# A change to a kernel

A Trainium2 kernel in raw Bass. Each change is traced through the code before it is run; then its result is given, and at the end why.

## The inputs

From the reference program:

~~~python
kernel_name = 'mk_gnn_resnorm_d2_gnn_r8_f70c3b'
~~~

The reference program's inputs, by name, type and shape:

~~~text
x: float32 [1250, 512]
src: int32 [21250]
dst: int32 [21250]
node_vec1: float32 [1250, 1]
L0_gnn_W1: float32 [512, 1024]
L0_gnn_b1: float32 [1024]
L0_gnn_W2: float32 [1024, 512]
L0_gnn_b2: float32 [512]
L0_gnn_eps: float32 [1]
L1_gnn_f_w1: float32 [64, 16]
L1_gnn_f_b1: float32 [16]
L1_gnn_f_w2: float32 [16, 16]
L1_gnn_f_b2: float32 [16]
L1_gnn_s1_w: float32 [4, 16, 512]
L1_gnn_s1_b: float32 [4, 512]
L1_gnn_b1_w: float32 [4, 16, 512]
L1_gnn_b1_b: float32 [4, 512]
L1_gnn_wq: float32 [4, 512, 512]
L1_gnn_bq: float32 [4, 512]
L1_gnn_wk: float32 [4, 512, 512]
L1_gnn_bk: float32 [4, 512]
L1_gnn_wv: float32 [4, 512, 512]
L1_gnn_bv: float32 [4, 512]
L1_gnn_wo: float32 [4, 512, 512]
L1_gnn_bo: float32 [4, 512]
L1_gnn_s2_w: float32 [4, 16, 512]
L1_gnn_s2_b: float32 [4, 512]
L1_gnn_b2_w: float32 [4, 16, 512]
L1_gnn_b2_b: float32 [4, 512]
L1_gnn_m_w1: float32 [4, 512, 512]
L1_gnn_m_b1: float32 [4, 512]
L1_gnn_m_w2: float32 [4, 512, 512]
L1_gnn_m_b2: float32 [4, 512]
~~~

## The kernel

This version passes the check below. Parts that the changes do not touch are left out, as marked.

~~~python
from contextlib import ExitStack
import numpy as np
import concourse.bass as bass
from concourse import mybir
ALU = mybir.AluOpType
ACT = mybir.ActivationFunctionType
AX = mybir.AxisListType
F32 = mybir.dt.float32
F32R = mybir.dt.float32r
BF16 = mybir.dt.bfloat16
F16 = mybir.dt.float16
I32 = mybir.dt.int32
P = 128
N = 1250
D = 512
# ... lines 16 to 19 left out
KD = D // P
NT = -(-N // P)
NP = NT * P
ET = 125
NE = E // ET
# ... lines 25 to 29 left out
BANK = 512
ROUND = 12582912.0
TWO_PI = (6.28125, 0.0019353071693331003, 1.0253131677018246e-11)
GROUPS = [(0, 512), (512, 512), (1024, N - 1024)]
# ... lines 34 to 56 left out
def turned_and_dense(product, dense, weights):
    jobs = []
    for i in range(NT + 1):
        mine = [(product, i, 0)] if i < NT else []
# ... lines 61 to 95 left out
    def __init__(self, jobs, before=None):
        self.jobs, self.products, self.before = jobs, [], before
        first = before.next_bank if before else 0
        self.made, self.act_out, self.dve_out, self.bank = {}, {}, {}, {}
        made, act, dve = before.end if before else (0, 0, 0)
        for kind, a, b in jobs:
# ... lines 102 to 123 left out
def gnn_kernel(nc, x_in, src, dst, noise, W1, b1, W2, b2, eps0, f_w1, f_b1, f_w2, f_b2, s1_w, s1_b,
# ... lines 125 to 159 left out
    x_first = nc.dram_tensor("x_first", (NT * P, D), F32, kind="Internal").ap()
    mask_dram = nc.dram_tensor("mask_dram", (NT, P, NP), F32, kind="Internal").ap()
    with ExitStack() as ctx:
        def sb(name, shape, dt=F32):
            return ctx.enter_context(nc.sbuf_tensor(name, shape, dt))
        def sem(name):
            return ctx.enter_context(nc.semaphore(name))
        ident_r = sb("ident", [P, P], F32R)
        ident = ident_r[:].bitcast(F32)
        freq = sb("freq", [32, 2])
        stat6 = sb("stat6", [P, NT, 6])
        mv = sb("mv", [P, NT, 2])
        rstd = sb("rstd", [P, NT])
        ve = sb("ve", [P, NT])
        half = sb("half", [P, 1])
        minus_one = sb("minus_one", [P, 1])
# ... lines 176 to 185 stand in the diff
        sb("slab", [P, sum(n for _, n in SLAB) // 4 + 8])
        offset = {}
        for name, size in SLAB:
            offset[name] = base
            base += size
# ... lines 191 to 197 stand in the diff
        v_low = at("x", 5120, "v_low", [P, NT, D], F32R)
        v_sum = at("x", 5120, "v_sum", [P, NT, D])
        yT = at("yp", 0, "yT", [P, 2, KD, NP], F32R)
        pT = at("yp", 0, "pT", [P, 2, NT + NT // 2, 2 * P], F32R)
        masks = [at("y", 0, "mask_y", [P, NP]), at("w", 0, "mask_w", [P, NP])] + [
            at("yp", 30720 + 5120 * n, f"mask_{n}", [P, NP]) for n in range(2)]
        q_parts = at("q_parts", 0, "q_parts", [P, 2, 2, 2 * P], F32R)
        w = at("w", 0, "w", [P, 2, 2, KD, D], F32R)
        w_raw = at("w", 0, "w_raw", [P, 2, 2, KD, D])
# ... lines 207 to 217 left out
        def turn_bank(half, R):
            return ps_flat[:, (3 + 2 * half) * BANK:(3 + 2 * half) * BANK + NT // 2 * P].rearrange("p (t r) -> p t r", r=P)[:, :, 0:R]
        def sums(gh, wd):
            return ps[:, 7, gh % 2 * 2 * P:gh % 2 * 2 * P + wd]
        def turned_places(gh, half):
# ... lines 223 to 230 stand in the diff
        phase = at("yp", 20480, "phase", [64, 2, N])
        xT = at("q", 0, "xT", [P, KD, N])
        x_high = at("w", 0, "x_high", [P, NT, D], F32R)
        x_low = at("x", 0, "x_low", [P, NT, D], F32R)
        mask_out = at("yp", 20480, "mask_out", [P, 2, NP])
        mask_log = at("yp", 30720, "mask_log", [P, 2, NP])
        hidden = at("kh", 0, "hidden", [P, H1 // P, N])
        w1_l0 = at("w", 20480, "w1_l0", [P, KD, H1])
        w2_l0 = at("w", 0, "w2_l0", [P, H1 // P, D])
        x1 = at("v", 0, "x1", [P, NT, D])
# ... lines 241 to 253 left out
        edge_of_i = at("yp", 24672, "edge_of_i", [NT, 2], I32)
        earlier = at("yp", 24704, "earlier", [NT, NT])
        rel = at("v", 0, "rel", [NT, 3, NE])
        emb = at("v", 0, "emb", [64, KD, N])
# ... lines 258 to 267 stand in the diff
        bounds_ready, bounds_turned = sem("bounds_ready"), sem("bounds_turned")
        dv = sem("dve_step")
        hot_ready, hot_used = sem("hot_ready"), sem("hot_used")
        gap_ready, dst_hot_ready, minus_dst_ready = sem("dst_gap_ready"), sem("dst_hot_ready"), sem("minus_dst_ready")
        counts_out = sem("counts_out")
        cond_dve, cond_act = sem("cond_dve"), sem("cond_act")
        made = sem("product_made")
        act_out, dve_out = sem("copied_by_scalar"), sem("copied_by_vector")
        stat_s, mv_ready, rstd_ready, ve_s, biased = (
            sem("stats_made"), sem("mean_var_ready"), sem("rstd_ready"), sem("ve"), sem("bias_added"))
        x_high_done, x_split, x_whole = sem("x_high"), sem("x_split"), sem("x_whole_again")
# ... lines 279 to 285 stand in the diff
        bv_in, bo_in, mb2_in = sem("bv_in"), sem("bo_in"), sem("m_b2_in")
        film_hi, film_ready = sem("film_high"), sem("film_ready")
        q_high, q_ready = sem("q_high"), sem("q_ready")
        o_high, o_ready = sem("o_high"), sem("o_ready")
        h_high, h_ready = sem("h_high"), sem("h_ready")
        scored, masked, negm_s, exp_done = sem("scored"), sem("masked"), sem("neg_max"), sem("exp_done")
        den_s, rec_ready, rec_turned, scaled = sem("denominator"), sem("reciprocal"), sem("reciprocal_turned"), sem("head_scaled")
        rec_clear = sem("reciprocals_cleared")
        rec_saved = [sem(f"reciprocal_saved_{n}") for n in range(2)]
        rep_in = [sem(f"reciprocal_spread_{n}") for n in range(4)]
        v_high, v_ready = sem("v_high"), sem("v_ready")
        x_spilled, x_back = sem("x_spilled"), [sem(f"x_back_{t}") for t in range(NT)]
        turned, p_high, p_ready, summed, head_out = sem("turned"), sem("weights_high"), sem("weights_ready"), sem("summed"), sem("head_out")
        x1_saved, x1_in, x1_late, added, y_out, out_s = sem("x1_saved"), sem("x1_in"), sem("x1_late"), sem("x1_added"), sem("y_out"), sem("out_written")
        passed = sem("passed_waits")
# ... lines 301 to 305 left out
        def all_edge_tiles(engine):
            found = []
            for j in range(0, NT, 4):
                n = min(4, NT - j)
                _, packed = nc.values_load_multi_w_load_instructions(table[0:1, j:j + n], engines=(engine,), min_val=0,
# ... lines 311 to 316 stand in the diff
            before = eng.snap(packed >> 14).with_bounds(min_val=0, max_val=NT * (NE // HOT + 1))
            return first, quads, before
        @block.sync
        def _(sp):
            for a, ind in enumerate((src, dst)):
                r = ind.rearrange("(t e) -> t e", e=ET)
                sp.dma_start(idx_rows[:, 2 * a, :], r[0:P]).then_inc(idx_in, 16)
                sp.dma_start(idx_rows[0:NE - P, 2 * a + 1, :], r[P:NE]).then_inc(idx_in, 16)
# ... lines 325 to 333 stand in the diff
            sp.dma_start(row_bias[:, 2, :], b2.rearrange("(o n) -> o n", o=1).broadcast_to([P, D])).then_inc(b2_in, 16)
            def load_col(n, b, i, s_):
                sp.dma_start(col_bias[:, n, :], b[i].rearrange("(m p) -> p m", p=P),
                             allow_slow_non_contiguous=True).then_inc(s_, 16)
            def load_row(n, b, i, s_):
# ... lines 339 to 347 stand in the diff
            load_col(0, bq, 0, bqk_in)
            load_col(1, bk, 0, bqk_in)
# ... lines 350 to 355 stand in the diff
            for n in range(2):
                sp.wait_ge(mask_saved[n], 16 * NT // 2)
            sp.dma_start(phase[0:32, 0, :], noise.rearrange("n o -> o n").broadcast_to([32, N])).then_inc(noise_in, 16)
            sp.wait_ge(padded, 2)
# ... lines 360 to 392 left out
            def spread_reciprocals(gh, i):
                wd = rows(2 * (gh // H)) + rows(2 * (gh // H) + 1)
                sp.wait_ge(rec_saved[gh % 2], (i * (GH // 2) + gh // 2 + 1) * 32)
                sp.dma_start(rep[:, gh % 4, 0:wd], rec_dram[gh % 4:gh % 4 + 1, 0:wd].broadcast_to([P, wd])).then_inc(rep_in[gh % 4], 16)
            def block_loads(c, more):
                i = c.block
                sp.wait_ge(film_ready, 2 * i + 1)
# ... lines 400 to 423 left out
                if more:
# ... lines 425 to 430 left out
                    sp.wait_ge(film_ready, 2 * i + 2)
# ... lines 432 to 460 left out
        def _(pool):
            nc.gpsimd.memset(ident[:], 0.0).then_inc(consts, 1)
            nc.gpsimd.memset(half[:], -0.5).then_inc(consts, 1)
# ... lines 464 to 466 left out
            nc.gpsimd.affine_select(out=ident_r[:], in_=ident[:], compare_op=ALU.not_equal, fill=1.0, base=0,
                                    pattern=[[-1, P]], channel_multiplier=1).then_inc(consts, 1)
            nc.gpsimd.iota(iota_n[:], [[1, NP]], base=0, channel_multiplier=0,
                           allow_small_or_imprecise_dtypes=True).then_inc(consts, 1)
            nc.gpsimd.iota(tl_i32[:], [[1, NE]], base=0, channel_multiplier=0).then_inc(consts, 1)
            nc.gpsimd.iota(edge_of_i[:], [[P, 2]], base=0, channel_multiplier=P).then_inc(consts, 1)
            nc.gpsimd.memset(earlier[:], 1.0).then_inc(consts, 1)
            pool.wait_ge(consts, CONSTS - 3)
            nc.gpsimd.affine_select(out=earlier[:], in_=earlier[:], compare_op=ALU.is_gt, fill=0.0, base=0,
                                    pattern=[[1, NT]], channel_multiplier=-1).then_inc(consts, 1)
            nc.gpsimd.memset(minus_one[:], -1.0).then_inc(consts, 1)
            nc.gpsimd.iota(freq[:, 0:1].bitcast(I32), [[0, 1]], base=1, channel_multiplier=1).then_inc(consts, 1)
            def rstd_of(t, n):
                R = rows(t)
                pool.wait_ge(mv_ready, n + 1)
                pool.sem_inc(passed)
                nc.gpsimd.tensor_scalar(ve[0:R, t:t + 1], mv[0:R, t, 1:2], EPS, None, ALU.add).then_inc(ve_s, 1)
# ... lines 484 to 500 stand in the diff
            for t in range(NT):
                xt = x[0:rows(t), t, :]
                nc.gpsimd.tensor_tensor(xt, x_low[0:rows(t), t, :].bitcast(F32), x_high[0:rows(t), t, :].bitcast(F32),
# ... lines 504 to 515 left out
            def add_bias(t, jl, c, row):
                R = rows(t)
                pool.wait_ge(dve_out, c.dve + jl.dve_out["FS", t, 0])
                nc.gpsimd.tensor_tensor(x[0:R, t, :], x[0:R, t, :], row_bias[0:R, row, :], ALU.add).then_inc(biased, 1)
# ... lines 520 to 523 left out
            def q_part(gh, i):
# ... lines 525 to 527 left out
                nc.gpsimd.tensor_tensor(q_parts[:, gh % 2, 1, 0:wd], q[:, h, g * 2 * P:g * 2 * P + wd],
                                        q_parts[:, gh % 2, 0, 0:wd].bitcast(F32), ALU.subtract).then_inc(q_ready, 1)
            def reciprocal(u, i):
# ... lines 531 to 533 left out
                pool.sem_inc(passed)
# ... lines 535 to 538 left out
            def scale_head_output(gh, i):
# ... lines 540 to 544 left out
                nc.gpsimd.tensor_tensor(outputs, outputs, rep[:, gh % 4, 0:wd], ALU.mult).then_inc(scaled, 1)
            def split_head_outputs(t, i):
                tile = slice(t * P, t * P + rows(t))
                pool.wait_ge(o_high, i * NT + t + 1)
                nc.gpsimd.tensor_tensor(kh[:, 1, :, tile], q[:, :, tile], kh[:, 0, :, tile].bitcast(F32),
                                        ALU.subtract).then_inc(o_ready, 1)
            def pool_block(c, more):
# ... lines 552 to 554 left out
                pool.sem_inc(passed)
# ... lines 556 to 608 left out
        def _(act):
# ... lines 610 to 648 left out
            for kind, a, b in l0.jobs:
# ... lines 650 to 661 left out
                c0, cn = GROUPS[b]
# ... lines 663 to 667 left out
            def q_part(gh, i, queries_out=None):
# ... lines 669 to 674 left out
                nc.scalar.copy(q_parts[:, gh % 2, 0, 0:wd], q[:, h, g * 2 * P:g * 2 * P + wd]).then_inc(q_high, 1)
# ... lines 676 to 679 left out
            def exp(u, i):
# ... lines 681 to 685 left out
                act.sem_inc(passed)
# ... lines 687 to 689 left out
            def products(jl, c, norm):
                for kind, a, b in jl.jobs:
# ... lines 692 to 706 left out
                    elif kind in ON_SCALAR:
                        act.wait_ge(made, c.made + jl.made[kind, a, b])
                        bank = ps[:, jl.bank[kind, a, b], :]
                        if kind == "T":
                            R = rows(a)
                            nc.scalar.copy(yT[:, 0, :, a * P:a * P + R],
                                           bank.rearrange("p (k r) -> p k r", r=P)[:, :, 0:R]).then_inc(act_out, 1)
                        elif kind == "K":
                            c0, cn = GROUPS[b]
# ... lines 716 to 719 left out
                        else:
                            c0, cn = GROUPS[b]
# ... lines 722 to 729 left out
                            nc.scalar.copy(kh[:, 0, a, c0:c0 + cn], relu_out[:, n % 2, 0:cn]).then_inc(h_high, 1)
            def attention(c):
                i = c.block
                for u, (g, h, k) in enumerate(UNITS):
# ... lines 734 to 742 left out
                    for half in range(2):
                        nc.scalar.copy(pT[:, 0, turned_places(gh, half), k * P:k * P + R], turn_bank(half, R)).then_inc(p_high, 1)
# ... lines 745 to 759 left out
        def _(dve):
            step = [0]
            def chain(ins):
                step[0] += 1
# ... lines 764 to 769 stand in the diff
                nc.vector.tensor_copy(idx_f[0:NE - P, 2 * a + 1, :], idx_rows[0:NE - P, 2 * a + 1, :]).then_inc(tiles_s, 1)
            dve.wait_ge(tiles_s, 4)
            for a, R in ((0, P), (1, NE - P)):
                chain(nc.vector.tensor_reduce(spans[0:R, 2 * a:2 * a + 1], idx_f[0:R, 2 + a, :], AX.X, ALU.min))
                chain(nc.vector.tensor_reduce(spans[0:R, 2 * a + 1:2 * a + 2], idx_f[0:R, 2 + a, :], AX.X, ALU.max))
                for n in (2 * a, 2 * a + 1):
                    nc.vector.tensor_copy(span[0:R, n, :], spans[0:R, n:n + 1].broadcast_to([R, NT])).then_inc(tiles_s, 1)
# ... lines 777 to 782 left out
            nc.vector.tensor_scalar(minus_dst[:], edge[:, 1, :], -1.0, None, ALU.mult).then_inc(minus_dst_ready, 1)
            chain(nc.vector.tensor_copy(tl_iota[:], tl_i32[:]))
            chain(nc.vector.tensor_copy(edge_of[:], edge_of_i[:]))
            dve.wait_ge(tiles_s, 12)
            nc.vector.tensor_scalar(rel[:, 0, :], tl[:, 1, :], edge_of[:, 0:1], None, ALU.is_ge)
            chain(nc.vector.tensor_scalar(rel[:, 1, :], tl[:, 0, :], edge_of[:, 1:2], None, ALU.is_lt))
            chain(nc.vector.tensor_tensor(rel[:, 0], rel[:, 0], rel[:, 1], ALU.mult))
            chain(nc.vector.scalar_tensor_tensor(rel[:, 2], rel[:, 0], -1024.0, tl_iota[:], ALU.mult, ALU.add))
            chain(nc.vector.scalar_tensor_tensor(rel[:, 1], tl_iota[:], 1.0, rel[:, 0], ALU.add, ALU.mult))
            first_tile, beyond, some = bounds[:, 0:1], bounds[:, 1:2], bounds[:, 2:3]
            chain(nc.vector.tensor_reduce(beyond, rel[:, 1], AX.X, ALU.max))
            chain(nc.vector.tensor_reduce(first_tile, rel[:, 2], AX.X, ALU.min))
            chain(nc.vector.tensor_scalar(some, first_tile, 0.0, 1024.0, ALU.is_lt, ALU.mult))
            chain(nc.vector.tensor_tensor(first_tile, first_tile, some, ALU.add))
            chain(nc.vector.tensor_scalar(beyond, beyond, 1.0, None, ALU.max))
            chain(nc.vector.scalar_tensor_tensor(first_tile, beyond, -1.0, first_tile, ALU.add, ALU.min))
            chain(nc.vector.tensor_tensor(beyond, beyond, first_tile, ALU.subtract))
            chain(nc.vector.tensor_scalar(beyond, beyond, 0.25, 0.375, ALU.mult, ALU.add))
            nc.vector.tensor_scalar(beyond, beyond, ROUND, ROUND, ALU.add, ALU.subtract).then_inc(bounds_ready, 1)
            dve.wait_ge(bounds_turned, 1)
            chain(nc.vector.tensor_copy(parts[:], ps[0:1, 7, 0:3 * NT].rearrange("p (a j) -> p a j", j=NT)))
            chain(nc.vector.scalar_tensor_tensor(parts[:, 0, :], parts[:, 1, :], float(QUADS_AT), parts[:, 0, :], ALU.mult, ALU.add))
# ... lines 805 to 811 stand in the diff
            def hots(j, t, n):
                for m in range(HOT):
                    dve.wait_ge(hot_used, n + m + 1)
                    src_hot = nc.vector.tensor_scalar(hot[0:ET, m, 0:NP], iota_n[0:ET],
                                                      edge[:, 0, bass.ds(t + m, 1)], None, ALU.is_equal)
                    if m < HOT - 2:
                        nc.vector.tensor_scalar(hot[0:ET, m, NP:NP + P], iota_n[0:ET, j * P:(j + 1) * P],
                                                edge[:, 1, bass.ds(t + m, 1)], None, ALU.is_equal).then_inc(hot_ready, 1)
                    else:
                        src_hot.then_inc(hot_ready, 1)
            for j, packed in enumerate(all_edge_tiles(mybir.EngineType.DVE)):
# ... lines 823 to 827 left out
            for t in range(NT):
                R = rows(t)
                nc.vector.tensor_tensor(x_low[0:R, t, :], x[0:R, t, :], x_high[0:R, t, :].bitcast(F32),
                                        ALU.subtract).then_inc(x_split, 1)
            def stats_begin(t):
                nc.vector.bn_stats(stat6[0:rows(t), t, :], x[0:rows(t), t, :]).then_inc(stat_s, 1)
            def stats_end(t, n):
                R = rows(t)
                dve.wait_ge(stat_s, n + 1)
                dve.sem_inc(passed)
# ... lines 838 to 841 left out
            def mask_tile(t):
# ... lines 843 to 847 left out
                nc.vector.tensor_scalar(mask_out[:, t % 2, :], counts[:, t, :], 0.5, NOTHING, ALU.is_lt,
                                        ALU.mult).then_inc(mask_dve, 1)
# ... lines 850 to 853 left out
            def noise_phases():
# ... lines 855 to 860 left out
                chain(nc.vector.tensor_scalar(ph, ph, step_of, None, ALU.mult))
                chain(nc.vector.tensor_scalar(kk, ph, float(1.0 / (2.0 * np.pi)), ROUND, ALU.mult, ALU.add))
                chain(nc.vector.tensor_scalar(kk, kk, ROUND, None, ALU.subtract))
                for part in TWO_PI:
                    chain(nc.vector.scalar_tensor_tensor(ph, kk, -part, ph, ALU.mult, ALU.add))
                nc.vector.tensor_scalar(emb[0:32, 0, :], ph, 3.1415925, -3.1415925, ALU.min, ALU.max).then_inc(cond_dve, 1)
                dve.wait_ge(cond_dve, 1)
                chain(nc.vector.scalar_tensor_tensor(kk, emb[0:32, 0, :], -1.0, emb[0:32, 0, :], ALU.mult, ALU.max))
                nc.vector.tensor_scalar(emb[0:32, 1, :], kk, -1.0, float(np.pi / 2), ALU.mult, ALU.add).then_inc(cond_dve, 1)
            def silu():
                dve.wait_ge(dve_out, l0.dve_out["C1", 2, 0])
                dve.sem_inc(cond_dve, 1)
                dve.wait_ge(cond_act, 3)
# ... lines 874 to 887 stand in the diff
                    continue
                if kind == "NB" and b * KD + a < NT:
                    mask_tile(b * KD + a)
                c0, cn = GROUPS[b if kind == "NB" else a]
# ... lines 892 to 894 left out
                bank = ps[:, l0.bank[kind, a, b], :]
                if kind == "NB":
                    if (a, b) == (0, 0):
                        dve.wait_ge(act_out, l0.act_out["XT", NT - 1, 0])
# ... lines 899 to 910 stand in the diff
            nc.vector.memset(v[:, NT - 1, :].bitcast(F32), 0.0).then_inc(tails_clear, 1)
            nc.vector.memset(v_low[:, NT - 1, :].bitcast(F32), 0.0).then_inc(tails_clear, 1)
            def v_low_part(t, i):
                dve.wait_ge(v_high, i * NT + t + 1)
                R = rows(t)
                nc.vector.tensor_tensor(v_low[0:R, t, :], v_sum[0:R, t, :], v[0:R, t, :].bitcast(F32),
                                        ALU.subtract).then_inc(v_ready, 1)
            def turn_reciprocals(gh, i):
                dve.wait_ge(rec_ready, i * U + 2 * gh + 2)
                dve.sem_inc(passed)
                nc.vector.transpose(rec_rows[:, gh % 4, :], rec[:, gh % 2, :]).then_inc(rec_turned, 1)
            def weights_low(u, i):
                gh, k = u // 2, u % 2
                R = rows(2 * (gh // H) + k)
                for half in range(2):
                    places = turned_places(gh, half)
                    dve.wait_ge(p_high, (i * U + u) * 2 + half + 1)
                    nc.vector.tensor_tensor(pT[:, 1, places, k * P:k * P + R], turn_bank(half, R),
                                            pT[:, 0, places, k * P:k * P + R].bitcast(F32), ALU.subtract).then_inc(p_ready, 1)
            def mask(u, i):
# ... lines 931 to 940 left out
                dve.sem_inc(passed)
# ... lines 942 to 944 left out
                nc.vector.tensor_scalar(small[0:R, u % 2, 1:2], small[0:R, u % 2, 0:1], -1.0, None,
                                        ALU.mult).then_inc(negm_s, 1)
# ... lines 947 to 951 left out
            def products(jl, c, norm):
                before = (norm + 1) * NT
                for kind, a, b in jl.jobs:
                    R = rows(a) if kind in ("Y", "N0", "T", "V", "WO", "M2") else P
                    if kind == "W":
# ... lines 957 to 959 left out
                        nc.vector.tensor_tensor(w[:, p, 1, :, :], w_raw[:, p, 1, :, :], w[:, p, 0, :, :].bitcast(F32),
                                                ALU.subtract).then_inc(w_ready, 1)
# ... lines 962 to 972 left out
                    if kind == "N0":
                        dve.wait_ge(rstd_ready, y_stats(a) + 1)
                        nc.vector.tensor_scalar(x[0:R, a, :], x[0:R, a, :], mv[0:R, a, 0:1], rstd[0:R, a:a + 1],
                                                ALU.subtract, ALU.mult).then_inc(l0_ready, 1)
                        dve.wait_ge(l0_ready, a + 1)
                        stats(a, n0_stats(a))
                        if a == NT - 1:
                            nc.vector.memset(kh[:, :, :, N:NP].bitcast(F32), 0.0).then_inc(tails_clear, 1)
                            dve.wait_ge(tails_clear, 3)
                        continue
                    if kind == "M1":
                        c0, cn = GROUPS[b]
                        n = b * KD + a
                        dve.wait_ge(h_high, c.block * 3 * KD + n + 1)
                        nc.vector.tensor_tensor(kh[:, 1, a, c0:c0 + cn], relu_out[:, n % 2, 0:cn],
                                                kh[:, 0, a, c0:c0 + cn].bitcast(F32), ALU.subtract).then_inc(h_ready, 1)
# ... lines 989 to 998 left out
                    bank = ps[:, jl.bank[kind, a, b], :]
                    mine = c.dve + jl.dve_out[kind, a, b]
                    if kind == "T":
                        turned_tile = bank.rearrange("p (k r) -> p k r", r=P)[:, :, 0:R]
                        high = yT[:, 0, :, a * P:a * P + R].bitcast(F32)
                        nc.vector.tensor_tensor(yT[:, 1, :, a * P:a * P + R], turned_tile, high,
                                                ALU.subtract).then_inc(dve_out, 1)
                    elif kind == "Q":
                        c0, cn = GROUPS[b]
# ... lines 1008 to 1011 left out
                    elif kind == "K":
                        c0, cn = GROUPS[b]
# ... lines 1014 to 1094 left out
        def _(pe):
            mm = nc.tensor.matmul
# ... lines 1097 to 1108 left out
            for a in range(2):
                nc.tensor.transpose(ps[0:NT, 2 + a, 0:P], span[:, a, :], ident[:])
                mine = nc.tensor.transpose(ps[0:NT, 2 + a, P:NE], span[0:NE - P, 2 + a, :], ident[0:NE - P, 0:NE - P])
            mine.then_inc(idx_t, 1)
# ... lines 1113 to 1115 left out
            def turn_x(t):
                R = rows(t)
                bank = bank_of(l0, ("XT", t, 0), zero_now)
                for k in range(KD):
                    mine = nc.tensor.transpose(bank[:, k * P:k * P + R], x[0:R, t, k * P:(k + 1) * P], ident[0:R, 0:R])
                mine.then_inc(made, 1)
# ... lines 1122 to 1124 left out
            for a, (value, onto) in enumerate(((0, ident), (1, ident), (1, earlier))):
                mine = mm(ps[0:1, 7, a * NT:(a + 1) * NT], bounds[:, value:value + 1], onto[0:NT, 0:NT], start=True, stop=True)
            mine.then_inc(bounds_turned, 1)
# ... lines 1128 to 1133 left out
            def count_block(j, place, quads, before):
                pe.wait_ge(counts_out, j + 1)
                def quad(q, first):
                    n = q * HOT
                    for m in range(HOT):
# ... lines 1139 to 1141 left out
                        for i in range(NT):
                            c0 = place * 3 * BANK + i * P
                            mine = mm(ps_flat[:, c0:c0 + P], hot[0:ET, m, i * P:(i + 1) * P], hot[0:ET, m, NP:NP + P],
                                      start=first and m == 0 and i % 4 == 0, stop=True, skip_group_check=True)
                        mine.then_inc(hot_used, 1)
# ... lines 1147 to 1149 left out
            pe.sem_inc(counts_out, 2)
# ... lines 1151 to 1155 left out
            def neighbour_sums(left, right):
                for kind, a, b in l0.jobs:
                    if kind == "NB":
                        c0, cn = GROUPS[b]
                        bank = bank_of(l0, (kind, a, b), zero_now)
                        for n in range(2):
                            for k in range(NT):
# ... lines 1163 to 1165 left out
                                mine = mm(bank[:, 0:cn], left[n](R, k)[:, a * P:(a + 1) * P], right(counts[0:R, k, c0:c0 + cn]),
                                          start=(n == 0 and k == 0), stop=(n == 1 and k == NT - 1))
                        mine.then_inc(made, 1)
# ... lines 1169 to 1173 left out
                               lambda part: part)
            for kind, a, b in l0.jobs:
                if kind in STEPS or kind in ("XT", "NB"):
                    continue
# ... lines 1178 to 1190 stand in the diff
                        pe.wait_ge(w1_in, 16)
                        pe.wait_ge(dve_out, l0.dve_out["NB", KD - 1, b])
                    for k in range(KD):
                        mine = mm(bank[:, 0:cn], w1_l0[:, k, a * P:(a + 1) * P], q[:, k, c0:c0 + cn],
                                  start=(k == 0), stop=(k == KD - 1))
                mine.then_inc(made, 1)
            PARTS = ((1, 0), (0, 1), (0, 0))
            def three_passes(to, left, right, first=True, final=True):
                for n, (a, b) in enumerate(PARTS):
                    mine = mm(to, left(a), right(b), start=first and n == 0, stop=final and n == 2)
                return mine
            def scores(u, i):
# ... lines 1203 to 1209 left out
                for b, (c0, cn) in enumerate(((0, 512), (512, 512), (1024, 256))):
                    mine = three_passes(ps[0:R, b, 0:cn], lambda n: q_parts[:, gh % 2, n, k * P:k * P + R],
                                        lambda n: kh[:, n, h, c0:c0 + cn])
                mine.then_inc(scored, 1)
            def weigh(gh, part, i):
# ... lines 1215 to 1224 left out
                for n, (a, b) in enumerate(((1, 0), (0, 0), (0, 1))):
                    if b == 1:
                        pe.wait_ge(p_ready, weights)
                    for t in HALVES[part]:
                        left = (v, v_low)[a][:, t, h * P:(h + 1) * P]
                        mine = mm(sums(gh, wd), left, pT[:, b, place + t, 0:wd], start=(n == 0 and t == 0),
                                  stop=(n == 2 and t == NT - 1))
                if part == 1:
                    mine.then_inc(summed, 1)
            def products(jl, c, norm):
                for kind, a, b in jl.jobs:
# ... lines 1236 to 1238 left out
                    if kind == "S0":
                        pe.wait_ge(dve_out, c.dve + jl.dve_out["V", NT - 4, 0])
                        pe.wait_ge(tails_clear, 3)
# ... lines 1242 to 1246 left out
                    bank = bank_of(jl, (kind, a, b), c)
                    if kind in ("FS", "FB"):
                        R = rows(a)
                        if a == 0 and kind == "FS":
# ... lines 1251 to 1258 stand in the diff
                            pe.wait_ge(w2_in, 16)
                        pe.wait_ge(act_out, l0.act_out["H", H1 // P - 1, min(a // 4, 2)])
                        for k in range(H1 // P):
                            mine = mm(bank[0:R, :], hidden[:, k, a * P:a * P + R], w2_l0[:, k, :], start=(k == 0),
                                      stop=(k == H1 // P - 1))
                    elif kind == "T":
                        R = rows(a)
                        pe.wait_ge(dve_out, c.dve + jl.dve_out["FB", a, 0])
                        for k in range(KD):
                            mine = nc.tensor.transpose(bank[:, k * P:k * P + R], y[0:R, a % 3, k * P:(k + 1) * P],
                                                       ident[0:R, 0:R])
                    elif kind in ("Q", "K", "M1"):
                        c0, cn = GROUPS[b]
# ... lines 1272 to 1276 left out
                        for k in range(KD):
                            mine = three_passes(bank[:, 0:cn], lambda n: w[:, p, n, k, a * P:(a + 1) * P],
                                                lambda n: yT[:, n, k, c0:c0 + cn], k == 0, k == KD - 1)
                    else:
# ... lines 1281 to 1289 left out
                        for k in range(KD):
                            mine = three_passes(bank[0:R, :], lambda n: left[:, n, k, a * P:a * P + R],
                                                lambda n: w[:, p, n, k, :], k == 0, k == KD - 1)
                    mine.then_inc(made, 1)
            def attention(c):
                i = c.block
                pe.wait_ge(dve_out, c.dve)
                for u, (g, h, k) in enumerate(UNITS):
# ... lines 1298 to 1303 left out
                    for half, tiles in enumerate(HALVES):
                        turn = turn_bank(half, R)
                        if u >= 1:
                            pe.wait_ge(p_ready, (i * U + u - 1) * 2 + half + 1)
                        for t in tiles:
                            if u:
                                mine = nc.tensor.transpose(turn[:, t - tiles[0], :].bitcast(F32R),
                                                           s_of(u)[:, t * P:(t + 1) * P].bitcast(F32R), ident_r[0:R, 0:R])
                            else:
                                mine = nc.tensor.transpose(turn[:, t - tiles[0], :], s_of(u)[:, t * P:(t + 1) * P], ident[0:R, 0:R])
                    mine.then_inc(turned, 1)
# ... lines 1315 to 1343 left out
~~~

## The check

Each version is built for the chip and then run in the instruction-level simulator with its race detector on. The run must end, and the outputs must be finite and agree with the reference within bounds. A version can fail by a data race, a semaphore race, a deadlock, NaN or inf, wrong values, a read of memory that it has not written, or a refusal by the build. The simulator fills memory that was never written with NaN and refuses most reads of bytes that still belong to an earlier tile.

## Change 1, to the kernel above

~~~diff
--- before.py
+++ after.py
@@ -176,10 +176,11 @@
         small = sb("small", [P, 2, 4])
         rec_rows = sb("rec_rows", [P, 4, 32])
         eps1 = sb("eps1", [P, 1])
+        low_rows = sb("low_rows", [P, 2])
         table = sb("table", [1, NT + 1], I32)
         col_bias = sb("col_bias", [P, 3, KD])
         l0_bias = sb("l0_bias", [P, H1 // P])
-        f_bias = sb("f_bias", [16, 2])
+        f_bias = sb("f_bias", [P, 2])
         SLAB = [("x", 20480), ("v_low", 5120), ("cond", 5024), ("q", 20480), ("kh", 40960), ("v", 20480), ("yp", 40960), ("q_parts", 4096),
                 ("w", 32768), ("y", 6144), ("film", 4096), ("film_raw", 4096), ("row_bias", 6144)]
         base = -(-nc.sbuf_base // 32) * 32
@@ -191,7 +192,7 @@
         def at(part, plus, name, shape, dt=F32):
             return nc.alloc_sbuf_tensor_at(name, shape, dt, offset=offset[part] + plus)
         x = at("x", 0, "x", [P, NT, D])
-        cond = at("cond", 0, "cond", [96, N], F32R)
+        cond = at("cond", 0, "cond", [P, N], F32R)
         q = at("q", 0, "q", [P, KD, N])
         kh = at("kh", 0, "kh", [P, 2, KD, NP], F32R)
         v = at("v", 0, "v", [P, NT, D], F32R)
@@ -223,8 +224,8 @@
             first = HALVES[half][0]
             return slice(first + half * (gh % 2) * (NT // 2), first + half * (gh % 2) * (NT // 2) + NT // 2)
         y = at("y", 0, "y", [P, 3, D])
-        film = at("film", 0, "film", [96, 2 * D], F32R)
-        film_raw = at("film_raw", 0, "film_raw_t", [96, 2 * D])
+        film = at("film", 0, "film", [P, D], F32R)
+        film_raw = at("film_raw", 0, "film_raw_t", [P, D])
         row_bias = at("row_bias", 0, "row_bias_t", [P, 3, D])
         relu_out = at("v", 0, "relu_out", [P, 2, D])
         counts = at("kh", 0, "counts", [P, NT, NP])
@@ -258,10 +259,13 @@
         edge = at("film", 0, "edge", [ET, 2, NEP])
         minus_dst = at("v", 10240, "minus_dst", [ET, NEP])
         dst_gap = at("v", 12288, "dst_gap", [ET, 2, P])
-        f_mats = at("q_parts", 0, "f_mats", [64, 32])
+        f_mats = at("q_parts", 0, "f_mats", [64, 16])
+        f_second = at("q_parts", 512, "f_second", [16, P])
+        cond_raw = at("v", 15000, "cond_raw", [P, N])
         ps = ctx.enter_context(nc.psum_tensor("ps", [P, 8, BANK], F32))
         ps_flat = ps[:].rearrange("p b c -> p (b c)")
         idx_in, x_in_s, small_in, noise_in = sem("idx_in"), sem("x_loaded"), sem("small_in"), sem("noise_in")
+        second_in, cond_clear = sem("second_in"), sem("cond_tiles_clear")
         w1_in, w2_in, b2_in = sem("w1_in"), sem("w2_in"), sem("b2_in")
         consts = sem("consts")
         idx_t, tiles_s = sem("idx_transposed"), sem("edge_tables")
@@ -279,7 +283,7 @@
         l0_twice, l0_ready = sem("x_twice"), sem("l0_normed")
         mask_ln, mask_dve, mask_ready, mask_saved = sem("mask_ln"), sem("mask_dve"), sem("mask_ready"), [sem(f"mask_saved_{n}") for n in range(2)]
         mask_in = [sem(f"mask_in_{n}") for n in range(4)]
-        padded, tails_clear = sem("padding_cleared"), sem("tails_clear")
+        padded, tails_clear, low_made = sem("padding_cleared"), sem("tails_clear"), sem("low_rows_made")
         w_in = [sem("w_in_first"), sem("w_in_second")]
         w_high, w_ready = sem("w_high"), sem("w_ready")
         bqk_in, mb1_in, film_in = sem("bq_bk_in"), sem("m_b1_in"), sem("film_in")
@@ -311,6 +315,7 @@
                                                                      max_val=2 ** 24 - 1)
                 found += packed
             return found
+        FILM_ROWS, FILM_BIAS, FILM_ONE = (0, 32, 48), (16, 18), 17
         def edge_tiles(eng, packed):
             first = eng.snap(packed & (QUADS_AT - 1)).with_bounds(min_val=0, max_val=NE - 1)
             quads = eng.snap((packed >> 8) & (BEFORE_AT // QUADS_AT - 1)).with_bounds(min_val=1, max_val=NE // HOT + 1)
@@ -325,9 +330,7 @@
             sp.dma_start(x[:, 0:NT - 1, :], x_in[0:(NT - 1) * P].rearrange("(t p) d -> p t d", p=P)).then_inc(x_in_s, 16)
             sp.dma_start(x[0:rows(NT - 1), NT - 1, :], x_in[(NT - 1) * P:N]).then_inc(x_in_s, 16)
             sp.dma_start(f_mats[0:64, 0:16], f_w1[:, :]).then_inc(small_in, 16)
-            sp.dma_start(f_mats[0:16, 16:32], f_w2[:, :]).then_inc(small_in, 16)
-            sp.dma_start(f_bias[:, 0:1], f_b1.rearrange("(p o) -> p o", o=1)).then_inc(small_in, 16)
-            sp.dma_start(f_bias[:, 1:2], f_b2.rearrange("(p o) -> p o", o=1)).then_inc(small_in, 16)
+            sp.dma_start(f_bias[0:16, 0:1], f_b1.rearrange("(p o) -> p o", o=1)).then_inc(small_in, 16)
             sp.dma_start(eps1[:], eps0.rearrange("(o n) -> o n", o=1).broadcast_to([P, 1])).then_inc(small_in, 16)
             sp.dma_start(l0_bias[:], b1.rearrange("(m p) -> p m", p=P), allow_slow_non_contiguous=True).then_inc(small_in, 16)
             sp.dma_start(w1_l0[:], W1.rearrange("(k p) n -> p k n", p=P)).then_inc(w1_in, 16)
@@ -339,9 +342,10 @@
                 sp.dma_start(row_bias[:, n, :], b[bass.ds(i, 1)].broadcast_to([P, D])).then_inc(s_, 16)
             def load_film(i, sw, sb_, bw, bb):
                 for c, (wt, bt) in enumerate(((sw, sb_), (bw, bb))):
-                    for r in range(3):
-                        sp.dma_start(film_raw[32 * r:32 * r + 16, c * D:(c + 1) * D], wt[i]).then_inc(film_in, 16)
-                        sp.dma_start(film_raw[32 * r + 16:32 * r + 17, c * D:(c + 1) * D], bt[bass.ds(i, 1)]).then_inc(film_in, 16)
+                    for r in FILM_ROWS:
+                        sp.dma_start(film_raw[64 * c + r:64 * c + r + 16, :], wt[i]).then_inc(film_in, 16)
+                    for r in FILM_BIAS:
+                        sp.dma_start(film_raw[64 * c + r:64 * c + r + 1, :], bt[bass.ds(i, 1)]).then_inc(film_in, 16)
             def load_w(kind, wt, i):
                 p = w_place(kind)
                 sp.dma_start(w_raw[:, p, 1, :, :], wt[i].rearrange("(k p) n -> p k n", p=P)).then_inc(w_in[p], 16)
@@ -350,6 +354,11 @@
             load_col(2, m_b1, 0, mb1_in)
             load_row(0, bv, 0, bv_in)
             load_row(1, bo, 0, bo_in)
+            sp.wait_ge(cond_clear, 2)
+            for c in range(2):
+                for r in FILM_ROWS:
+                    sp.dma_start(f_second[:, 64 * c + r:64 * c + r + 16], f_w2[:, :]).then_inc(second_in, 16)
+                    sp.dma_start(f_bias[64 * c + r:64 * c + r + 16, 1:2], f_b2.rearrange("(p o) -> p o", o=1)).then_inc(second_in, 16)
             for t in range(NT):
                 sp.wait_ge(mask_ready, t + 1)
                 sp.dma_start(mask_dram[t], mask_out[:, t % 2, :]).then_inc(mask_saved[t % 2], 16)
@@ -484,17 +493,26 @@
                 pool.wait_ge(ve_s, n + 1)
                 nc.gpsimd.tensor_tensor(rstd[0:R, t:t + 1], ve[0:R, t:t + 1], half[0:R, :], ALU.pow).then_inc(rstd_ready, 1)
             def split_film(n):
-                pool.wait_ge(film_in, (n + 1) * 12 * 16)
+                pool.wait_ge(film_in, (n + 1) * 2 * (len(FILM_ROWS) + len(FILM_BIAS)) * 16)
                 pool.sem_inc(passed)
-                nc.gpsimd.tensor_copy(film[:], film_raw[:]).then_inc(film_hi, 1)
+                nc.gpsimd.tensor_tensor(film[:], film_raw[:], low_rows[:, 0:1].broadcast_to([P, D]), ALU.mult).then_inc(film_hi, 1)
                 pool.wait_ge(film_hi, n + 1)
-                nc.gpsimd.tensor_tensor(film[64:96, :], film_raw[64:96, :], film[64:96, :].bitcast(F32),
-                                        ALU.subtract).then_inc(film_ready, 1)
+                nc.gpsimd.tensor_tensor(film[:], film_raw[:], film[:].bitcast(F32), ALU.subtract).then_inc(film_ready, 1)
                 pool.wait_ge(film_ready, n + 1)
             nc.gpsimd.memset(film_raw[:], 0.0).then_inc(padded, 1)
             pool.wait_ge(padded, 1)
-            nc.gpsimd.affine_select(out=film_raw[0:32, 0:D], in_=film_raw[0:32, 0:D], compare_op=ALU.not_equal, fill=1.0,
-                                    base=-17, pattern=[[0, D]], channel_multiplier=1).then_inc(padded, 1)
+            nc.gpsimd.affine_select(out=film_raw[0:32, :], in_=film_raw[0:32, :], compare_op=ALU.not_equal, fill=1.0,
+                                    base=-FILM_ONE, pattern=[[0, D]], channel_multiplier=1).then_inc(padded, 1)
+            pool.wait_ge(padded, 2)
+            for n, (rows_of, value) in enumerate((((0, P), 0.0), ((32, 64), 1.0), ((32, 48), 0.0), ((96, P), 1.0), ((96, 112), 0.0))):
+                if n:
+                    pool.wait_ge(low_made, n)
+                nc.gpsimd.memset(low_rows[rows_of[0]:rows_of[1], 0:1], value).then_inc(low_made, 1)
+            for n, row in enumerate((FILM_BIAS[1], 64 + FILM_BIAS[1])):
+                pool.wait_ge(low_made, 5 + n)
+                nc.gpsimd.affine_select(out=low_rows[:, 0:1], in_=low_rows[:, 0:1], compare_op=ALU.not_equal, fill=1.0,
+                                        base=-row, pattern=[[0, 1]], channel_multiplier=1).then_inc(low_made, 1)
+            pool.wait_ge(low_made, 7)
             pool.wait_ge(made, l0.made["NB", KD - 1, 2])
             pool.wait_ge(x_in_s, 32)
             pool.wait_ge(b2_in, 16)
@@ -764,6 +782,11 @@
                 ins.then_inc(dv, 1)
                 dve.wait_ge(dv, step[0])
             dve.wait_ge(consts, CONSTS)
+            nc.vector.memset(f_second[:], 0.0).then_inc(cond_clear, 1)
+            chain(nc.vector.memset(f_bias[:], 1.0))
+            dve.sem_inc(cond_clear, 1)
+            for (r0, r1), value in (((0, P), 0.0), ((32, 48), 1.0), ((96, 112), 1.0)):
+                chain(nc.vector.memset(low_rows[r0:r1, 1:2], value))
             dve.wait_ge(idx_in, 64)
             for a in range(2):
                 nc.vector.tensor_copy(idx_f[:, 2 * a, :], idx_rows[:, 2 * a, :]).then_inc(tiles_s, 1)
@@ -805,7 +828,7 @@
             chain(nc.vector.tensor_reduce(most[:], parts[:, 1, :], AX.X, ALU.max))
             chain(nc.vector.tensor_copy(table[:, NT:NT + 1], most[:]))
             nc.vector.scalar_tensor_tensor(table[:, 0:NT], parts[:, 2, :], float(BEFORE_AT), parts[:, 0, :], ALU.mult, ALU.add).then_inc(tiles_s, 1)
-            dve.wait_ge(small_in, 16 * 6)
+            dve.wait_ge(small_in, 16 * 4)
             chain(nc.vector.tensor_scalar(eps1[:], eps1[:], 1.0, None, ALU.add))
             dve.wait_ge(tiles_s, TILES_DONE)
             dve.sem_inc(hot_used, HOT)
@@ -874,14 +897,11 @@
                 chain(nc.vector.tensor_scalar(emb[0:16, 1, :], emb[0:16, 1, :], 1.0, None, ALU.add))
                 chain(nc.vector.reciprocal(emb[0:16, 1, :], emb[0:16, 1, :]))
                 nc.vector.tensor_tensor(emb[0:16, 2, :], emb[0:16, 0, :], emb[0:16, 1, :], ALU.mult).then_inc(cond_dve, 1)
-                chain(nc.vector.memset(emb[0:32, 3, :], 1.0))
             def condition_parts():
                 dve.wait_ge(dve_out, l0.dve_out["C2", 2, 0])
-                nc.vector.tensor_copy(cond[0:32, :], emb[0:32, 3, :]).then_inc(cond_dve, 1)
+                nc.vector.tensor_scalar(cond[:], cond_raw[:], low_rows[:, 1:2], None, ALU.mult).then_inc(cond_dve, 1)
                 dve.wait_ge(cond_dve, 5)
-                nc.vector.tensor_copy(cond[64:96, :], emb[0:32, 3, :]).then_inc(cond_dve, 1)
-                nc.vector.tensor_tensor(cond[32:64, :], emb[0:32, 3, :], cond[0:32, :].bitcast(F32),
-                                        ALU.subtract).then_inc(cond_dve, 1)
+                nc.vector.tensor_tensor(cond[:], cond_raw[:], cond[:].bitcast(F32), ALU.subtract).then_inc(cond_dve, 2)
                 dve.wait_ge(cond_dve, 7)
             for kind, a, b in l0.jobs:
                 if kind not in ON_VECTOR:
@@ -899,12 +919,13 @@
                     nc.vector.scalar_tensor_tensor(q[:, a, c0:c0 + cn], xT[:, a, c0:c0 + cn], eps1[:, 0:1],
                                                    bank[:, 0:cn], ALU.mult, ALU.add).then_inc(dve_out, 1)
                 elif kind == "C1":
-                    nc.vector.tensor_scalar(emb[0:16, 0, c0:c0 + cn], bank[0:16, 0:cn], f_bias[:, 0:1], None,
+                    nc.vector.tensor_scalar(emb[0:16, 0, c0:c0 + cn], bank[0:16, 0:cn], f_bias[0:16, 0:1], None,
                                             ALU.add).then_inc(dve_out, 1)
                     if a == 2:
                         silu()
                 else:
-                    nc.vector.tensor_scalar(emb[0:16, 3, c0:c0 + cn], bank[0:16, 0:cn], f_bias[:, 1:2], None,
+                    dve.wait_ge(second_in, 16 * 4 * len(FILM_ROWS))
+                    nc.vector.tensor_scalar(cond_raw[:, c0:c0 + cn], bank[:, 0:cn], f_bias[:, 1:2], None,
                                             ALU.add).then_inc(dve_out, 1)
                     if a == 2:
                         condition_parts()
@@ -1178,13 +1199,14 @@
                 bank = bank_of(l0, (kind, a, b), zero_now)
                 if kind == "C1":
                     pe.wait_ge(cond_act, 2)
-                    pe.wait_ge(small_in, 16 * 6)
+                    pe.wait_ge(small_in, 16 * 4)
                     c0, cn = GROUPS[a]
                     mine = mm(bank[0:16, 0:cn], f_mats[0:64, 0:16], phase[0:64, 0, c0:c0 + cn], start=True, stop=True)
                 elif kind == "C2":
                     pe.wait_ge(cond_dve, 4)
+                    pe.wait_ge(second_in, 16 * 4 * len(FILM_ROWS))
                     c0, cn = GROUPS[a]
-                    mine = mm(bank[0:16, 0:cn], f_mats[0:16, 16:32], emb[0:16, 2, c0:c0 + cn], start=True, stop=True)
+                    mine = mm(bank[:, 0:cn], f_second[:], emb[0:16, 2, c0:c0 + cn], start=True, stop=True)
                 elif kind == "H":
                     c0, cn = GROUPS[b]
                     if a == 0:
@@ -1251,8 +1273,8 @@
                             pe.wait_ge(film_ready, norm + 1)
                             if jl is qkv0:
                                 pe.wait_ge(cond_dve, 7)
-                        c0 = 0 if kind == "FS" else D
-                        mine = mm(bank[0:R, :], cond[:, a * P:a * P + R], film[:, c0:c0 + D], start=True, stop=True)
+                        half = slice(0, 64) if kind == "FS" else slice(64, P)
+                        mine = mm(bank[0:R, :], cond[half, a * P:a * P + R], film[half, :], start=True, stop=True)
                     elif kind == "Y":
                         R = rows(a)
                         if a == 0:
~~~

### Trace

1. The diff in order.
 - New `low_rows` [P,2]; `f_bias` grows from [16,2] to [P,2].
 - `cond` becomes [P,N]; `film` and `film_raw` become [P,D].
 - `f_mats` shrinks to [64,16]; new `f_second` [16,P] at q_parts+512; new `cond_raw` [P,N] at v+15000.
 - New semaphores `second_in`, `cond_clear`, `low_made`; new row constants.
 - SP: the `f_w2` and `f_b2` loads leave the first group; `f_b1` goes to `f_bias[0:16, 0:1]`; `load_film` is reshaped; new loads follow `sp.wait_ge(cond_clear, 2)`.
 - Pool: `split_film` rewritten; seven `low_rows` column 0 writes.
 - DVE: memsets of `f_second`, `f_bias` and `low_rows` column 1; `small_in` waits of 64; `condition_parts`; C2 copy.
 - PE: C2 matmul to 128 rows; FS/FB take partition halves.

2. Space and overlays. `cond` takes 1250*4 = 5000 bytes of a 5024-byte part. `film` takes 512*4 = 2048 of 4096. `cond_raw` covers v bytes 15000 to 20000 of 20480. `emb` is [64, KD, N], so `emb[:, 3]` begins at 3*5000 = 15000: `cond_raw` replaces exactly the plane that held C2's result. `f_mats` ends at byte 64 of q_parts, `f_second` covers 512 to 1024, and the part has 4096. Other tenants of q_parts may be among the omitted lines. The named `sb` growth is a few bytes per partition.

3. Film counts. `load_film` issues per c three weight loads and two bias loads, so 2*(3+2) = 10 transfers, 160 increments. `split_film(0)` waits for 1*2*5*16 = 160, and `split_film(1)` for 320. These agree.

4. Film values. Does each row get the right part? Column 0 of `low_rows` ends as 0 on 0..31 except row 18, 0 on 32..47, 1 on 48..63, and the same pattern plus 64. The first product leaves a rounded copy on the rows marked 1 and zero elsewhere; the subtraction then leaves the high part on rows marked 0 and the remainder on rows marked 1. Rows 0 and 32 carry high weights, 48 low weights, 16 high bias, 18 low bias. Row 17 is set to 1.0 by the `affine_select` with base -17 on `film_raw[0:32, :]`, for the scale half only. The in-place subtraction waits for `film_hi`. The values are consistent.

5. Condition values. `f_second` repeats `f_w2` at columns 64c + 0, 32, 48, and is zero in the rest; `f_bias[:, 1]` holds `f_b2` there and 1.0 in the rest, so rows 16, 17 and 18 of `cond_raw` are 1. Column 1 of `low_rows` is 1 on 32..47 and 96..111, so `cond` ends with the remainder there and the high part elsewhere. The 64-row contraction yields high*high, film-high*cond-low and film-low*cond-high. This is the three-product scheme.

6. `cond_dve`. Value 4 stands after silu; the first tensor op makes 5, and the second adds 2 to reach 7. PE waits for 4 and 7. The totals close. The Trainium skill says compute semaphores increment by 1; `then_inc(cond_dve, 2)` departs from that wording, and the printed lines do not show that a builder refuses it.

7. `small_in`. The remaining loads are `f_mats`, `f_bias`, `eps1` and `l0_bias`: four transfers, 64 increments, matched by both printed waits. Any `small_in` wait in the omitted Scalar lines cannot be checked.

8. `second_in`. The loop issues 2 halves * 3 rows * 2 loads = 12 transfers, 192 increments; the waits are 16*4*3 = 192. Both DVE and PE wait before reading. `cond_clear` reaches 2 from the `f_second` memset and the `sem_inc` that follows `chain(nc.vector.memset(f_bias[:], 1.0))`, so the `f_second` and column 1 loads start after the clears.

9. Does that wait also cover the column 0 load? SP's opening group holds `sp.dma_start(f_bias[0:16, 0:1], f_b1...)`, which is issued with `f_mats`, `eps1` and `l0_bias`. Before it the SP stream has only the `idx_rows` loads and the `x` loads, all plain starts without a wait. `sp.wait_ge(cond_clear, 2)` comes much later, after `load_row(1, bo, 0, bo_in)`. Hence nothing holds the `f_b1` transfer back behind the memset.

10. The opposite order: could the memset be behind the transfer? On DVE the lines are `dve.wait_ge(consts, CONSTS)`, the `f_second` memset, then the memset of `f_bias[:]`, which is [P,2] and so covers partitions 0..15 of column 0. The printed increments of `consts` come from Pool's constant building. The first DVE wait on `small_in` is `dve.wait_ge(small_in, 16 * 4)`, far below. `dve.wait_ge(idx_in, 64)` also stands after the memset, and would not order a different transfer anyway, since it counts only the `idx_rows` loads, issued before the `f_b1` load.

11. So two writers touch `f_bias[0:16, 0:1]`: a transfer counted on `small_in`, and a Vector memset. Neither waits for the other. If the transfer lands first, 1.0 overwrites `f_b1` and C1's bias is wrong; in the other order the values are right. The missing order exists on every schedule, so a race detector sees it whatever the timing.

12. Remaining places. The two writers of `low_rows` use separate columns. The Pool reads column 0 after `low_made` reaches 7, and DVE reads column 1 after its chained memsets. The C2 matmul writes 128 x 512 fp32 at most, one bank, and `emb[0:16, 2]` is awaited by `cond_dve` 4. FS/FB operands both start at partition 0 or both at 64.

13. Weighing. Column 1 of `f_bias` is guarded by `cond_clear`, column 0 is not, and the memset covers both. This conflict is near the start of the kernel and independent of timing; wrong values would be only a possible consequence, and a hidden `small_in` count is unknown. The forecast is a data race on `f_bias`.

Verdict before the run: it fails with a data race (chance of passing: 4 in 100).

### Result

The version was refused by the build.

~~~text
AssertionError: SBUF tensor cond_raw_108 offset=125464 not aligned to 32
  line 1363, in kernel: gnn_kernel(nc, *args)
  line 264, in gnn_kernel: cond_raw = at("v", 15000, "cond_raw", [P, N])
  line 193, in at: return nc.alloc_sbuf_tensor_at(name, shape, dt, offset=offset[part] + plus)
~~~

## Trying a fix

The build refuses `cond_raw` because its start, 125464, is not a multiple of 32. The change's own line sets it: `at("v", 15000, "cond_raw", [P, N])`. Subtracting 15000 gives the start of `v`, 110464 = 3452*32, so the part is aligned, while 15000 leaves 24 over 32. `emb[:, 3]` could begin there because it is a slice, not an allocation. The next aligned distance is 15008, still above `emb[:, 2]`, and 15008 + 5000 = 20008 fits in 20480. `f_second` at 512 has no such slip. The refusal came before the fault of steps 9 to 11 could show: `memset(f_bias[:], 1.0)` and the unguarded `f_b1` transfer share column 0. Only column 1 needs the ones, so narrowing the memset removes that conflict without a wait.

~~~diff
--- before.py
+++ after.py
@@ -262,5 +262,5 @@
         f_mats = at("q_parts", 0, "f_mats", [64, 16])
         f_second = at("q_parts", 512, "f_second", [16, P])
-        cond_raw = at("v", 15000, "cond_raw", [P, N])
+        cond_raw = at("v", 15008, "cond_raw", [P, N])
         ps = ctx.enter_context(nc.psum_tensor("ps", [P, 8, BANK], F32))
         ps_flat = ps[:].rearrange("p b c -> p (b c)")
@@ -784,5 +784,5 @@
             dve.wait_ge(consts, CONSTS)
             nc.vector.memset(f_second[:], 0.0).then_inc(cond_clear, 1)
-            chain(nc.vector.memset(f_bias[:], 1.0))
+            chain(nc.vector.memset(f_bias[:, 1:2], 1.0))
             dve.sem_inc(cond_clear, 1)
             for (r0, r1), value in (((0, P), 0.0), ((32, 48), 1.0), ((96, 112), 1.0)):
~~~

The aligned start passes the allocation test, and the tensor stays inside `v` and clear of the last plane of `emb` still read. The narrowed memset no longer meets the `f_b1` transfer, and C1 reads only rows 0 to 15 of column 0. Risks remain in omitted lines: a Scalar wait for the old `small_in` total, or another tenant of `v` or `q_parts`. The increment of 2 on `cond_dve` is also untested. A pass is more likely than not. Chance of passing: 68 in 100.

The patched version passed the check.

The run confirms that 15008 is accepted as a start and that the patched version passes the whole check, the increment of 2 on `cond_dve` included; it was not run on a chip. The patch cures the refusal and gives up nothing of the change. No run tested the narrowed memset alone, so the race it removes rests on the printed lines. The risks in omitted lines were guesses, and none showed.

## Why change 1 failed

The rule that decides the case comes from the message: an SBUF tensor placed by address with `alloc_sbuf_tensor_at`, called as `at` calls it here, must start at a multiple of 32 bytes. Before the change nothing was placed at `v` plus 15000; C2's result went to `emb[:, 3]`, an index inside a tensor placed at offset 0 of `v`, and an index is not checked as an allocation. For the second suspect the rule is that a transfer and an engine write to the same bytes must be ordered.

On a chip. The build refuses this version, so no program exists and nothing reaches a chip.

The trace in hindsight. The fault is missed in step 2. It sets down that "`cond_raw` covers v bytes 15000 to 20000 of 20480" and closes on size and overlap, assuming any byte offset may begin a tensor. Every other printed `at` offset is a multiple of 32 (24672, 24704, 10240, 12288, 512), `base` is rounded to 32, and `cond` needs 5000 bytes but its part has 5024. That pattern pointed at the rule.

Steps 9 to 11 name a second fault: the memset of `f_bias[:]` against the `f_b1` transfer. On the printed lines nothing orders the two, so the suspicion is likely sound, but it was not run, because the build stopped first. The patched version does not have it, since its memset leaves column 0 alone. Step 13 ranked that conflict first, though a build refusal precedes any simulated access.

To carry over. When a change gives a new tensor an explicit SBUF address, reduce its full start address, the part's start plus the offset, modulo 32 as well as checking its end. An offset copied from a slice inside a larger tensor need not be a legal start for a tensor of its own.
